# A change to a kernel

A Trainium2 kernel in raw Bass. Each change is traced through the code before it is run; then its result is given, and at the end why.

## The inputs

From the reference program:

~~~python
kernel_name = 'mk_prb_d1_jaxref_r4_2e98cc'
~~~

The reference program's inputs, by name, type and shape:

~~~text
L0_attn_x: float32 [4, 1024, 256]
L0_attn_Wq: float32 [256, 256]
L0_attn_bq: float32 [256]
L0_attn_Wk: float32 [256, 256]
L0_attn_bk: float32 [256]
L0_attn_Wv: float32 [256, 256]
L0_attn_bv: float32 [256]
L0_ffn_Wg: float32 [16, 256]
L0_ffn_We_gate: float32 [16, 128, 256]
L0_ffn_We_up: float32 [16, 128, 256]
L0_ffn_We_down: float32 [16, 256, 128]
L0_ffn_Ws_gate: float32 [512, 256]
L0_ffn_Ws_up: float32 [512, 256]
L0_ffn_Ws_down: float32 [256, 512]
L0_ffn_Wsg: float32 [1, 256]
~~~

## The kernel

This version passes the check below. Parts that the changes do not touch are left out, as marked.

~~~python
from contextlib import ExitStack
import numpy as np
import concourse.bass as bass
from concourse import mybir
F32 = mybir.dt.float32
F32R = mybir.dt.float32r
BF16 = mybir.dt.bfloat16
I32 = mybir.dt.int32
U32 = mybir.dt.uint32
ALU = mybir.AluOpType
ACT = mybir.ActivationFunctionType
X = mybir.AxisListType.X
P = 128
NB, NT, D = 4, 1024, 256
TILES = NB * NT // P
BT = NT // P
KD = D // P
NE, HID = 16, 128
SH = 512
SJ = SH // P
TOPK = 2
CT = 4
CHUNK = CT * P
NCH = TILES // CT
BLOCKS = TOPK * TILES + NE
PAIRS = BLOCKS // 2
RC = NE + 2
EPS = 1e-5
XR = 4
XF = 4
BANK = 512
HI, LO = 0, 1
PASSES = ((HI, HI), (HI, LO), (LO, HI))
def shape_constants():
    p = np.arange(P)
    col = np.arange(TILES * NE)
    j, e = p // NE, p % NE
    before = [(e[:, None] == col[None, :] % NE) & (P // NE * c + j[:, None] < col[None, :] // NE)
              for c in range(TILES * NE // P)]
    bf = np.concatenate([
        (p[:, None] < p[None, :]),
        np.ones((P, 2), bool),
        (e[:, None] == np.arange(NE)[None, :]),
        *before,
    ], axis=1).astype(np.float32)
    f = np.concatenate([
        np.eye(P, dtype=np.float32),
        np.tile(np.arange(NE, dtype=np.float32), (P, 1)),
        np.tile((np.arange(NE)[None, :] <= np.arange(NE)[:, None]).reshape(-1).astype(np.float32), (P, 1)),
        np.tile(np.arange(BLOCKS, dtype=np.float32), (P, 1)),
    ], axis=1)
    return f, bf
class Signal:
    def __init__(self, sem):
        self.sem, self.count = sem, 0
class Queue:
    def __init__(self):
        self.steps = []
    def __call__(self, waits, fn, signal=None, by=1):
        event = None
        if signal is not None:
            signal.count += by
            event = (signal, signal.count)
        self.steps.append(([w for w in waits if w is not None], fn, signal, by))
        return event
    def emit(self, engine):
        seen = {}
        for waits, fn, signal, by in self.steps:
            for s, value in waits:
                if seen.get(s, 0) < value:
                    engine.wait_ge(s.sem, value)
                    seen[s] = value
            ins = fn(engine)
            if signal is not None:
                ins.then_inc(signal.sem, by)
def build(nc, x, Wq, bq, Wk, bk, Wv, bv, Wg, We_gate, We_up, We_down, Ws_gate, Ws_up, Ws_down, Wsg,
          const_f, const_b, out):
    ctx = ExitStack()
    with ctx:
        top = [(nc.sbuf_base + 63) // 64 * 64]
        def region(nbytes):
            at = top[0]
            top[0] += (nbytes + 31) // 32 * 32
            assert top[0] <= nc.sbuf_usable_end, top[0]
            return at
        def at(name, off, shape, dt=F32):
            return nc.alloc_sbuf_tensor_at(name, shape, dt, offset=off)
        def own(name, shape, dt=F32):
            size = 4 if dt in (F32, F32R, I32, U32) else 2
            return at(name, region(size * int(np.prod(shape[1:]))), shape, dt)
        acc = own("acc", [P, TILES, D])
        EWC = 3 * D
        r_ew = region(NE * 2 * EWC * 4)
        r_w = region(24576)
        r_h = region(16384)
        r_xt = region(16384)
        r_xn = region(4096)
        r_st = region(6144)
# ... lines 99 to 101 left out
        stage_s = at("stage_s", r_h, [P, 3, 4 * D])
        xT = at("xT", r_xt, [P, 2, 2, KD, CHUNK], F32R)
        xn = at("xn", r_xn, [P, CT, D])
        stage_e = at("stage_e", r_st, [P, 2, 3 * D])
        xTf = at("xTf", r_ew + 4 * 2 * EWC * 4, [P, XF, BANK])
        xn_r = at("xn_r", r_ew + 6 * 2 * EWC * 4, [P, XF, 2, D])
        last_e = r_ew + (NE - 1) * 2 * EWC * 4
        cb_before = at("cb_before", last_e, [P, TILES * NE // P, TILES * NE], BF16)
# ... lines 110 to 112 left out
        top8 = at("top8", last_e3, [P, TILES, 8])
        idx8 = at("idx8", last_e3 + 1024, [P, TILES, 8], U32)
        hot = at("hot", last_e3 + 2048, [P, 3, TILES, NE], BF16)
        tot_b = at("tot_b", last_e3 + 5120, [P, TILES * NE // P, P], BF16)
        lg = at("lg", last_e3 - 2 * EWC * 4, [P, TILES, RC])
        blk_tmp = at("blk_tmp", last_e2, [P, BLOCKS, NE])
        xg = at("xg", r_xn, [P, XR, 2, D])
        xgT = at("xgT", r_xt, [P, 2, 2, 2 * KD * P], F32R)
        silg = at("silg", r_h, [P, 2, 2, HID])
        hg = at("hg", r_h + 2048, [P, 2, 2, HID])
        hgT = at("hgT", r_h + 4096, [P, 2, 2, 2 * P], F32R)
        yg = at("yg", r_h + 8192, [P, XR, 2, D])
        wqkv = at("wqkv", r_w, [P, 2, 3, KD, D], F32R)
        xbT = [at("xbT_hi", r_w + 12288, [P, KD, NT], F32R),
               at("xbT_lo", r_xt + 8192, [P, KD, NT], F32R)]
        xr = at("xr", r_w + 20480, [P, CT, D])
        qT = at("qT", r_ew, [P, 2, KD, NT], F32R)
        kT = at("kT", r_ew + 16384, [P, 2, 2, KD, NT], F32R)
        vv = at("vv", r_ew + 49152, [P, 2, 2, BT, D], F32R)
        pT = at("pT", r_ew + 81920, [P, 2, 2, NT], F32R)
        pr = at("pr", r_h, [P, 2, NT])
        vf = at("vf", r_h + 8192, [P, CT, D])
        ys = at("ys", r_xn, [P, 2, 2, D])
        cf = own("cf", [P, P + NE + NE * NE + BLOCKS])
        ident = cf[:, 0:P]
        iota_e = cf[:, P:P + NE]
        tri_e = cf[:, P + NE:P + NE + NE * NE]
        iota_b = cf[:, P + NE + NE * NE:]
        cb = own("cb", [P, P + 2 + NE], BF16)
        earlier = cb[:, 0:P]
        ones = cb[:, P:P + 1]
        same_e = cb[:, P + 2:P + 2 + NE]
        CB = P + 2 + NE
        router = own("router", [P, KD, RC])
        sil = own("sil", [P, 2, BANK])
        mv = own("mv", [P, TILES, 2])
        st6 = own("st6", [P, TILES, 6])
        var_q = own("var_q", [P, TILES])
        std0 = own("std0", [P, TILES])
        fetched = own("fetched", [P, 1])
        quot = own("quot", [P, TILES])
        negm = own("negm", [P, TILES])
        std1 = own("std1", [P, TILES])
        rstd = own("rstd", [P, TILES])
        ek = own("ek", [P, TOPK, TILES])
        gap = own("gap", [P, TILES])
        score = own("score", [P, 3, TILES])
        slotf = own("slotf", [P, TOPK, TILES])
        slot = own("slot", [P, TOPK, TILES], U32)
        nblk_i = own("nblk_i", [P, 2, NE], I32)
        nblk = own("nblk", [P, 3, NE])
        tri_tmp = slot_tmp
        blk_f = own("blk_f", [P, BLOCKS])
        blk_e = own("blk_e", [P, BLOCKS], I32)
        bqk = own("bqk", [P, 2, KD])
        bqs = own("bqs", [P, KD])
        bvb = own("bvb", [P, D])
        nmax = own("nmax", [P, 2])
        lsum = own("lsum", [P, 2])
        rsum = own("rsum", [P, 2])
        router_in = at("router_in", r_st, [P, D])
        stage_qkv = [at("stage_q", r_w + 20480, [P, KD, D]), at("stage_k", r_w + 22528, [P, KD, D]),
                     at("stage_v", r_xn + 2 * D * 4 * XR, [P, KD, D])]
        zero = at("zero", r_xt + 8192, [P, 2 * D * 2])
        ps = ctx.enter_context(nc.psum_tensor("ps", [P, 8, BANK], F32))
        xtab = nc.dram_tensor("xtab", (BLOCKS * P, D), F32, kind="Internal").ap()
        ytab = nc.dram_tensor("ytab", (BLOCKS * P, D), F32, kind="Internal").ap()
        def sig(name):
            return Signal(ctx.enter_context(nc.semaphore(name)))
        pe, act, dve, pool, sp = (Queue() for _ in range(5))
        x_t = x.rearrange("(i p) d -> p i d", p=P)
        out_t = out.rearrange("(i p) d -> p i d", p=P)
        s_cf, s_cb, s_ri = sig("const_f_loaded"), sig("const_b_loaded"), sig("router_loaded")
        s_x = [sig(f"x_loaded{c}") for c in range(NCH)]
        s_ss = [sig(f"shared_w_loaded{n}") for n in range(3)]
        s_bias = sig("bias_loaded")
        s_se = [sig(f"expert_w_loaded{n}") for n in range(2)]
        s_zero = sig("zero_made")
        s_zf = sig("table_zeroed")
        def load(q, dst, src, signal, waits=()):
            return q(waits, lambda e: e.dma_start(dst, src), signal, 16)
        def load_x(q, c):
            return load(q, acc[:, CT * c:CT * c + CT, :], x_t[:, CT * c:CT * c + CT, :], s_x[c])
        x_in = [load_x(sp, 0)]
        const_in = load(act, cf[:, :], const_f, s_cf)
        x_in += [load_x(act, 1)]
        x_in += [load_x(sp, c) for c in range(2, NCH)]
        router_zeroed = pool([], lambda e: e.memset(router_in[:, :], 0.0), sig("router_in_zeroed"))
        zero_made = pool([], lambda e: e.memset(zero[:, :], 0.0), s_zero)
        load(act, router_in[0:NE, :], Wg, s_ri, [router_zeroed])
        router_in_ev = load(act, router_in[NE:NE + 1, :], Wsg, s_ri)
        for n, w in enumerate((Ws_gate, Ws_up)):
            load(sp, stage_s[:, n, :].rearrange("p (r c) -> p r c", c=D),
                 w.rearrange("(r p) c -> p r c", p=P), s_ss[n])
        load(sp, stage_s[:, 2, :].rearrange("p (r c) -> p r c", c=SH),
             Ws_down.rearrange("(r p) c -> p r c", p=P), s_ss[2])
        load(sp, cb[:, :], const_b[:, 0:CB], s_cb)
        cb_in = load(sp, cb_before[:, :, :], const_b[:, CB:].rearrange("p (c n) -> p c n", n=TILES * NE), s_cb)
        for n, b in enumerate((bq, bk)):
            sp([], lambda e, n=n, b=b: e.dma_start(bqk[:, n, :], b.rearrange("(k p) -> p k", p=P),
                                                   allow_slow_non_contiguous=True), s_bias, 16)
        bias_in = load(sp, bvb[:, :], bass.AP(tensor=bv.tensor, offset=bv.offset, ap=[[0, P], [1, D]]), s_bias)
        def zero_table():
            zrows = 4 * P
            for n in range(BLOCKS * P // zrows):
                ev = load(sp, xtab[n * zrows:(n + 1) * zrows, :].rearrange("(p r) d -> p (r d)", p=P),
                          zero[:, :], s_zf, [zero_made])
            return ev
        a_hi, d_lo = sig("hi_written"), sig("lo_written")
        def split(src, hi, lo, waits, scale=None, bias=None, out_waits=()):
            if bias is not None:
                f = lambda e: e.activation(hi, src, ACT.Identity, bias=bias)
            elif scale is not None:
                f = lambda e: e.activation(hi, src, ACT.Copy, scale=scale)
            else:
                f = lambda e: e.activation(hi, src, ACT.Copy)
            hi_done = act([*waits, *out_waits], f, a_hi)
            hif = hi.bitcast(F32)
            if bias is not None:
                g = lambda e: e.scalar_tensor_tensor(out=lo, in0=src, scalar=bias, in1=hif,
                                                     op0=ALU.add, op1=ALU.subtract)
            elif scale is not None:
                g = lambda e: e.scalar_tensor_tensor(out=lo, in0=src, scalar=scale, in1=hif,
                                                     op0=ALU.mult, op1=ALU.subtract)
            else:
                g = lambda e: e.tensor_tensor(lo, src, hif, ALU.subtract)
            return dve([hi_done], g, d_lo)
        def product(dst, stationary, moving, waits, signal=None, steps=KD):
            n, total, ev = 0, steps * len(PASSES), None
            for k in range(steps):
                for a, b in PASSES:
                    last = n == total - 1
                    ev = pe(waits if n == 0 else [],
                            lambda e, a=a, b=b, k=k, n=n, last=last: e.matmul(
                                dst, stationary(a, k), moving(b, k), start=(n == 0), stop=last),
                            signal if last else None)
                    n += 1
            return ev
        def turn(dst, srcs, waits, signal):
            ev = None
            for n, s in enumerate(srcs):
                last = n == len(srcs) - 1
                ev = pe(waits if n == 0 else [],
                        lambda e, n=n, s=s: e.transpose(dst[:, n * P:(n + 1) * P], s, ident),
                        signal if last else None)
            return ev
        p_t = sig("transposed")
        t_free = [None] * 4
        t_banks = [0, 1, 2, 3]
        t_next = [0]
        def turn_bank():
            t_next[0] += 1
            return t_banks[t_next[0] % len(t_banks)]
        def turn_and_split(srcs, hi, lo, waits, scale=None, out_waits=()):
            b = turn_bank()
            n = len(srcs) * P
            ready = turn(ps[:, b, :], srcs, [*waits, t_free[b]], p_t)
            t_free[b] = split(ps[:, b, 0:n], hi, lo, [ready], scale=scale, out_waits=out_waits)
            return t_free[b]
        act([zero_made], lambda e: e.activation(fetched[:, :], zero[:, 0:1], ACT.Sqrt))
        p_r, a_r = sig("router_turned"), sig("router_copied")
        def turn_router():
            last = ps[:, 7, :]
            t = turn(last, [router_in[:, k * P:(k + 1) * P] for k in range(KD)], [const_in, router_in_ev], p_r)
            return act([t], lambda e: e.activation(
                router[:, :, :], last[:, 0:KD * P].rearrange("p (k n) -> p k n", k=KD)[:, :, 0:RC], ACT.Copy), a_r)
        d_st, d_mv, d_var, a_std = sig("stats"), sig("mean_var"), sig("var_eps"), sig("std")
        d_rec, d_std1, d_std2, d_rstd = sig("rec_std"), sig("std_a"), sig("std_b"), sig("rstd")
        d_xn, a_xn, d_negm = sig("normed"), sig("normed_a"), sig("neg_mean")
        rstd_ev, std_ev, negm_ev = [None] * NCH, [None] * NCH, [None] * NCH
        def stats(c):
            ts = slice(CT * c, CT * c + CT)
            for i in range(CT * c, CT * c + CT):
                s = dve([x_in[c]], lambda e, i=i: e.bn_stats(st6[:, i, :], acc[:, i, :]), d_st)
            for i in range(CT * c, CT * c + CT):
                m = dve([s], lambda e, i=i: e.bn_aggr(mv[:, i, :], st6[:, i, :]), d_mv)
            v = dve([m], lambda e: e.tensor_scalar(var_q[:, ts], mv[:, ts, 1], EPS, 0.25, ALU.add, ALU.mult), d_var)
            std_ev[c] = act([v], lambda e: e.activation(std0[:, ts], var_q[:, ts], ACT.Sqrt), a_std)
        def inverse_std(c):
            ts = slice(CT * c, CT * c + CT)
            r = dve([std_ev[c]], lambda e: e.reciprocal(quot[:, ts], std0[:, ts]), d_rec)
            r = dve([r], lambda e: e.tensor_tensor(quot[:, ts], quot[:, ts], var_q[:, ts], ALU.mult), d_std1)
            r = dve([r], lambda e: e.tensor_tensor(std1[:, ts], quot[:, ts], std0[:, ts], ALU.add), d_std2)
            rstd_ev[c] = dve([r], lambda e: e.reciprocal(rstd[:, ts], std1[:, ts]), d_rstd)
            negm_ev[c] = dve([rstd_ev[c]], lambda e: e.scalar_tensor_tensor(
                out=negm[:, ts], in0=mv[:, ts, 0], scalar=-1.0, in1=rstd[:, ts], op0=ALU.mult, op1=ALU.mult), d_negm)
        def norm(dst, src, i, waits, signal):
            return dve([rstd_ev[i // CT], *waits], lambda e: e.tensor_scalar(
                dst, src, mv[:, i, 0:1], rstd[:, i:i + 1], ALU.subtract, ALU.mult), signal)
        a_xf, p_lg, d_lg = sig("xTf_copied"), sig("logits"), sig("logits_copied")
        d_top, d_idx = sig("top_found"), sig("top_index_found")
        xn_free = [[] for _ in range(CT)]
        xnr_free = [None] * XF
        xf_free = [None] * XF
        xf_ready = {}
        QT = TILES // 4
        def tokens_turn(g):
            r, b = g % XF, turn_bank()
            i, j = 2 * g, 2 * g + 1
            by_v = norm(xn_r[:, r, 0, :], acc[:, i, :], i, [xnr_free[r]], d_xn)
            by_a = act([negm_ev[j // CT], xnr_free[r]], lambda e: e.activation(
                xn_r[:, r, 1, :], acc[:, j, :], ACT.Identity, bias=negm[:, j:j + 1], scale=rstd[:, j:j + 1]), a_xn)
            ready = turn(ps[:, b, :], [xn_r[:, r, n, k * P:(k + 1) * P] for n in range(2) for k in range(KD)],
                         [by_v, by_a, t_free[b]], p_t)
            xnr_free[r] = ready
            xf_ready[g] = act([ready, xf_free[r]], lambda e: e.activation(xTf[:, r, :], ps[:, b, :], ACT.Copy), a_xf)
            t_free[b] = xf_ready[g]
        def logits(g):
            r = g % XF
            for n, i in enumerate((2 * g, 2 * g + 1)):
                q = i // QT
                dst = ps[:, 4 + q, (i % QT) * RC:(i % QT + 1) * RC]
                for k in range(KD):
                    src = xTf[:, r, (n * KD + k) * P:(n * KD + k + 1) * P]
                    ev = pe([xf_ready[g], router_ready], lambda e, dst=dst, src=src, k=k: e.matmul(
                        dst, src, router[:, k, :], start=(k == 0), stop=(k == KD - 1)),
                        p_lg if (n, k) == (1, KD - 1) else None)
            xf_free[r] = ev
            return ev
        def best_experts(q, done):
            cp = dve([done], lambda e: e.tensor_copy(
                lg[:, q * QT:(q + 1) * QT, :], ps[:, 4 + q, 0:QT * RC].rearrange("p (t n) -> p t n", n=RC)), d_lg)
            for i in range(q * QT, (q + 1) * QT):
                m = dve([cp], lambda e, i=i: e.max(top8[:, i, :], lg[:, i, 0:NE]), d_top)
            for i in range(q * QT, (q + 1) * QT):
                n = dve([m], lambda e, i=i: e.max_index(idx8[:, i, :], top8[:, i, :], lg[:, i, 0:NE]), d_idx)
            return n
        def shared_weights(n):
            if n < 2 * KD:
                w, k = divmod(n, KD)
                srcs = [stage_s[:, w, r * D + k * P:r * D + (k + 1) * P] for r in range(SJ)]
            else:
                w = 2
                srcs = [stage_s[:, 2, r * SH + k * P:r * SH + (k + 1) * P]
                        for k in (2 * (n - 2 * KD), 2 * (n - 2 * KD) + 1) for r in range(KD)]
            cols = slice(n * BANK, (n + 1) * BANK)
            return turn_and_split(srcs, sw[:, HI, cols], sw[:, LO, cols], [const_in, (s_ss[w], 16)])
        stage_free = [None, None]
        ew_loaded, ew_ready = [None] * NE, [None] * NE
        def expert_load(x_):
            r = x_ % 2
            load(sp, stage_e[:, r, 0:D], We_gate[x_], s_se[r], [stage_free[r]])
            load(sp, stage_e[:, r, D:2 * D], We_up[x_], s_se[r])
            ew_loaded[x_] = load(sp, stage_e[:, r, 2 * D:3 * D].rearrange("p (r h) -> p r h", h=HID),
                                 We_down[x_].rearrange("(r p) h -> p r h", p=P), s_se[r])
        def expert_turn(x_, out_waits=()):
            r = x_ % 2
            srcs = [stage_e[:, r, n * D + k * P:n * D + (k + 1) * P] for k in range(KD) for n in range(2)]
            turn_and_split(srcs, ew[:, x_, HI, 0:2 * D], ew[:, x_, LO, 0:2 * D], [ew_loaded[x_]], out_waits=out_waits)
            srcs = [stage_e[:, r, 2 * D + n * P:2 * D + (n + 1) * P] for n in range(2)]
            ew_ready[x_] = turn_and_split(srcs, ew[:, x_, HI, 2 * D:], ew[:, x_, LO, 2 * D:], [], out_waits=out_waits)
            stage_free[r] = (p_t, p_t.count)
            if x_ + 2 < NE:
                expert_load(x_ + 2)
        stats(0)
        stats(1)
        inverse_std(0)
        for g in range(TILES // 2 + 1):
            if g < TILES // 2:
                tokens_turn(g)
                if g == 0:
                    router_ready = turn_router()
                    stage_free[:] = [router_ready] * 2
                    expert_load(0)
                    expert_load(1)
                    table_zeroed = zero_table()
                if g % 2 == 0 and g // 2 + 2 < NCH:
                    stats(g // 2 + 2)
                if g % 2 == 1 and g // 2 + 1 < NCH:
                    inverse_std(g // 2 + 1)
            if 8 <= g < 14:
                sw_all = shared_weights(g - 8)
            if g > 0:
                done = logits(g - 1)
                if 2 * g % QT == 0 and g < TILES // 2:
                    best_experts(2 * g // QT - 1, done)
        t_banks[:] = [0, 1]
        d_small = sig("routing_step")
        p_small = sig("routing_product")
        def small(waits, fn):
            last = (d_small, d_small.count) if d_small.count else None
            return dve([*waits, last], fn, d_small)
        def chosen():
            for k in range(TOPK):
                b = small([lg_ready], lambda e, k=k: e.tensor_copy(ek[:, k, :], idx8[:, :, k]))
            g = small([], lambda e: e.tensor_tensor(gap[:, :], top8[:, :, 0], top8[:, :, 1], ALU.subtract))
            for k in range(TOPK):
                c = small([b], lambda e, k=k: e.tensor_tensor(
                    hot[:, k, :, :], iota_e.unsqueeze(1).to_broadcast([P, TILES, NE]),
                    ek[:, k, :].unsqueeze(2).to_broadcast([P, TILES, NE]), ALU.is_equal))
            both = small([c], lambda e: e.tensor_tensor(hot[:, 2, :, :], hot[:, 0, :, :], hot[:, 1, :, :], ALU.add))
            a_sc = sig("scores")
            act([g], lambda e: e.activation(score[:, 0, :], gap[:, :], ACT.Sigmoid))
            act([], lambda e: e.activation(score[:, 1, :], gap[:, :], ACT.Sigmoid, scale=-1.0))
            scores_ready = act([lg_ready], lambda e: e.activation(score[:, 2, :], lg[:, :, NE], ACT.Sigmoid), a_sc)
            return both, scores_ready
        def ranks(both):
            per = P // NE
            for n in range(TILES // per):
                t = pe([both, cb_in], lambda e, n=n: e.matmul(
                    ps[:, 7, n:n + 1], hot[:, 2, n * per:(n + 1) * per, :], ones, start=True, stop=True),
                    p_small if n == TILES // per - 1 else None)
            tb = small([t], lambda e: e.tensor_copy(
                tot_b[:, :, :], ps[:, 7, 0:TILES // per].unsqueeze(2).to_broadcast([P, TILES // per, P])))
            pe([], lambda e: e.matmul(ps[:, 6, :], earlier, hot[:, 2, :, :], start=True, stop=False))
            for n in range(TILES // per):
                r = pe([tb], lambda e, n=n: e.matmul(ps[:, 6, :], tot_b[:, n, :], cb_before[:, n, :],
                                                     start=False, stop=(n == TILES // per - 1)))
            for n in range(TILES // per):
                r = pe([tb], lambda e, n=n: e.matmul(ps[:, 7, 16:16 + NE], tot_b[:, n, :], same_e,
                                                     start=(n == 0), stop=(n == TILES // per - 1)),
                       p_small if n == TILES // per - 1 else None)
            return r
        def slots(r):
            a = small([r], lambda e: e.tensor_scalar(nblk_i[:, 0, :], ps[:, 7, 16:16 + NE], float(P - 1), None, ALU.add))
            a = small([a], lambda e: e.tensor_scalar(nblk_i[:, 1, :], nblk_i[:, 0, :], 7, None, ALU.logical_shift_right))
            nb = small([a], lambda e: e.tensor_copy(nblk[:, 0, :], nblk_i[:, 1, :]))
            tt = slot_tmp[:, 0:NE, :]
            a = small([nb], lambda e: e.tensor_tensor(
                tt, tri_e.rearrange("p (a b) -> p a b", b=NE),
                nblk[:, 0, :].unsqueeze(1).to_broadcast([P, NE, NE]), ALU.mult))
            a = small([a], lambda e: e.tensor_reduce(nblk[:, 1, :], tt, X, ALU.add))
            a = small([a], lambda e: e.tensor_tensor(nblk[:, 2, :], nblk[:, 1, :], nblk[:, 0, :], ALU.subtract))
            s = small([a], lambda e: e.scalar_tensor_tensor(
                out=slot_tmp[:, :, :], in0=nblk[:, 2, :].unsqueeze(1).to_broadcast([P, TILES, NE]), scalar=float(P),
                in1=ps[:, 6, :].rearrange("p (t n) -> p t n", n=NE), op0=ALU.mult, op1=ALU.add))
            blk2 = blk_tmp[:, 0:TILES, :]
            for k in range(TOPK):
                m = small([s], lambda e, k=k: e.tensor_tensor(blk2, slot_tmp[:, :, :], hot[:, k, :, :], ALU.mult))
                m = small([m], lambda e, k=k: e.tensor_reduce(slotf[:, k, :], blk2, X, ALU.add))
            slots_ready = small([m], lambda e: e.tensor_copy(slot[:, :, :], slotf[:, :, :]))
            m = small([a, m], lambda e: e.tensor_tensor(
                blk_tmp[:, :, :], nblk[:, 1, :].unsqueeze(1).to_broadcast([P, BLOCKS, NE]),
                iota_b.unsqueeze(2).to_broadcast([P, BLOCKS, NE]), ALU.is_le))
            m = small([m], lambda e: e.tensor_reduce(blk_f[:, :], blk_tmp[:, :, :], X, ALU.add))
            blk_ready = small([m], lambda e: e.tensor_scalar(blk_e[:, :], blk_f[:, :], float(NE - 1), None, ALU.min))
            return slots_ready, blk_ready
        xT_ready = [None] * NCH
        xT_free = [None, table_zeroed]
        s_sc = [sig(f"scattered{n}") for n in range(CT)]
        def tokens_normed(c):
            for n in range(CT):
                i = CT * c + n
                normed = norm(xn[:, n, :], acc[:, i, :], i, xn_free[n], d_xn)
            return normed
        def tokens_in(c, normed):
            for k in range(KD):
                xT_ready[c] = turn_and_split(
                    [xn[:, n, k * P:(k + 1) * P] for n in range(CT)],
                    xT[:, c % 2, HI, k, :], xT[:, c % 2, LO, k, :], [normed],
                    out_waits=[xT_free[c % 2]])
            for n in range(CT):
                xn_free[n] = [(p_t, p_t.count)]
        def scatter(c, normed):
            for n in range(CT):
                i = CT * c + n
                for k in range(TOPK):
                    ev = pool([slots_ready, table_zeroed, normed], lambda e, i=i, n=n, k=k: e.indirect_dma_start(
                        out=xtab, out_offset=bass.IndirectOffsetOnAxis(ap=slot[:, k, i:i + 1], axis=0),
                        in_=xn[:, n, :], in_offset=None, bounds_check=BLOCKS * P - 1, oob_is_err=True),
                        s_sc[n], 16)
                xn_free[n].append(ev)
        p_g, p_u, a_sil, d_h, p_d, d_sh = (sig(n) for n in (
            "gate", "up", "silu", "hidden", "shared_down", "shared_added"))
        a_hh, d_hl = sig("hidden_hi"), sig("hidden_lo")
        h_free = [None, None]
        h_ready = [None] * SJ
        hT_free = [sw_all]
        turns = [0]
        def gate_up(c, j):
            r = turns[0] % 2
            turns[0] += 1
            bg, bu = 2 + 2 * r, 3 + 2 * r
            gcol = lambda b, k: sw[:, b, k * SH + j * P:k * SH + (j + 1) * P]
            ucol = lambda b, k: sw[:, b, (KD + k) * SH + j * P:(KD + k) * SH + (j + 1) * P]
            mov = lambda b, k: xT[:, c % 2, b, k, :]
            gate = product(ps[:, bg, :], gcol, mov, [xT_ready[c], sw_all, gu_free[r]], p_g)
            up = product(ps[:, bu, :], ucol, mov, [], p_u)
            if j == SJ - 1:
                xT_free[c % 2] = up
            s = act([gate, h_free[r]], lambda e: e.activation(sil[:, r, :], ps[:, bg, :], ACT.Silu), a_sil)
            h = dve([s, up], lambda e: e.tensor_tensor(sil[:, r, :], sil[:, r, :], ps[:, bu, :], ALU.mult), d_h)
            gu_free[r] = h
            return j, r, h
        def hidden(j, r, h):
            hi = act([h, hT_free[0]], lambda e: e.activation(hT[:, HI, j, :], sil[:, r, :], ACT.Copy), a_hh)
            h_ready[j] = dve([hi], lambda e: e.tensor_tensor(
                hT[:, LO, j, :], sil[:, r, :], hT[:, HI, j, :].bitcast(F32), ALU.subtract), d_hl)
            h_free[r] = h_ready[j]
        def down(c):
            for n in range(CT):
                b = 6 + n // 2
                st = lambda a, j, n=n: hT[:, a, j, n * P:(n + 1) * P]
                mo = lambda a, j: sw[:, a, 2 * KD * SH + j * D:2 * KD * SH + (j + 1) * D]
                done = product(ps[:, b, (n % 2) * D:(n % 2 + 1) * D], st, mo,
                               [h_ready[SJ - 1], down_free[n // 2]] if n % 2 == 0 else [], p_d, steps=SJ)
                if n % 2:
                    for m in (n - 1, n):
                        i = CT * c + m
                        down_free[n // 2] = dve(
                            [done, scores_ready, xT_ready[c]], lambda e, i=i, m=m, b=b: e.scalar_tensor_tensor(
                                out=acc[:, i, :], in0=ps[:, b, (m % 2) * D:(m % 2 + 1) * D],
                                scalar=score[:, 2, i:i + 1], in1=acc[:, i, :], op0=ALU.mult, op1=ALU.add), d_sh)
            hT_free[0] = done
        gu_free = [t_free[3], (d_lg, d_lg.count)]
        normed = tokens_normed(0)
        tokens_in(0, normed)
        lg_ready = best_experts(3, done)
        both, scores_ready = chosen()
        held = [gate_up(0, 0)]
        ranked = ranks(both)
        slots_ready, blk_ready = slots(ranked)
        down_free = [slots_ready, blk_ready]
        scatter(0, normed)
        late = list(range(NE))
        for c in range(NCH):
            for j in range(SJ):
                if (c, j) != (0, 0):
                    held.append(gate_up(c, j))
                if j == (0 if c else 2) and c + 1 < NCH:
                    normed = tokens_normed(c + 1)
                if j == 1 and c > 0:
                    down(c - 1)
                if j >= 1:
                    for h in held:
                        hidden(*h)
                    held = []
                if j == (1 if c else 3) and c + 1 < NCH:
                    tokens_in(c + 1, normed)
                    scatter(c + 1, normed)
                if j in (2, 3) and late:
                    x_ = late.pop(0)
                    expert_turn(x_, [blk_ready, scores_ready])
        all_scattered = [(s, s.count) for s in s_sc]
        s_xg = [sig(f"block_loaded{n}") for n in range(XR)]
        s_yg = [sig(f"block_stored{n}") for n in range(XR)]
        p_bt, p_bg, p_bh, p_by = (sig(n) for n in ("blk_turned", "blk_gate_up", "blk_h_turned", "blk_down"))
        a_bs, d_bh = sig("blk_silu"), sig("blk_hidden")
        q_by = [sig("blk_copied_v"), sig("blk_copied_a")]
        bt_free = list(t_free)
        xg_free = [(p_t, p_t.count)] * XR
        xgT_ready, h_done, hgT_ready = [None] * PAIRS, [None] * PAIRS, [None] * PAIRS
        xgT_free = [(p_u, p_u.count)] * 2
        ew_all = ew_ready[NE - 1]
        expert_of = {}
        def blk_load(b):
            q = b % XR
            return load(sp, xg[:, q, :, :], xtab[b * 2 * P:(b + 1) * 2 * P, :].rearrange("(n p) d -> p n d", p=P),
                        s_xg[q], [*all_scattered, xg_free[q]])
        def blk_turn(b, loaded):
            r, q = b % 2, b % XR
            t = turn(ps[:, r, :], [xg[:, q, n, k * P:(k + 1) * P] for n in range(2) for k in range(KD)],
                     [loaded, bt_free[r]], p_bt)
            xg_free[q] = t
            bt_free[r] = split(ps[:, r, :], xgT[:, r, HI, :], xgT[:, r, LO, :], [t], out_waits=[xgT_free[r]])
            xgT_ready[b] = bt_free[r]
        def read_experts(e, b):
            _, values = nc.values_load_multi_w_load_instructions(
                blk_e[0:1, 2 * b:2 * b + 4], engines=[mybir.EngineType.PE], min_val=0, max_val=NE - 1,
                skip_runtime_bounds_check_because="the chip clamps each block's expert to the last one")
            for n, value in enumerate(values):
                expert_of[2 * b + n] = value
        def weights(b, n, part, c0, width):
            return ew[:, bass.ds(expert_of[2 * b + n], 1), part, c0:c0 + width].rearrange("p a c -> p (a c)")
        def blk_gate_up(b):
            r = b % 2
            if b % 2 == 0:
                pe([blk_ready], lambda e: read_experts(e, b))
            for n in range(2):
                for q, (k, (a, w)) in enumerate([(k, pw) for k in range(KD) for pw in PASSES]):
                    last = q == KD * len(PASSES) - 1
                    done = pe([xgT_ready[b], ew_all, bg_free[r]], lambda e, n=n, k=k, a=a, w=w, q=q, last=last: e.matmul(
                        ps[:, 2 + r, n * D:(n + 1) * D], xgT[:, r, a, (n * KD + k) * P:(n * KD + k + 1) * P],
                        weights(b, n, w, k * 2 * HID, 2 * HID), start=(q == 0), stop=last), p_bg if last else None)
            xgT_free[r] = done
            gu = ps[:, 2 + r, :].rearrange("p (n c) -> p n c", n=2)
            s = act([done, silg_free[r]], lambda e: e.activation(silg[:, r, :, :], gu[:, :, 0:HID], ACT.Silu), a_bs)
            h = dve([s, hg_free[r]], lambda e: e.tensor_tensor(
                hg[:, r, :, :], silg[:, r, :, :], gu[:, :, HID:2 * HID], ALU.mult), d_bh)
            silg_free[r] = bg_free[r] = h_done[b] = h
        def blk_hidden(b):
            r = b % 2
            t = turn(ps[:, 4 + r, :], [hg[:, r, n, :] for n in range(2)], [h_done[b], bh_free[r]], p_bh)
            hg_free[r] = t
            bh_free[r] = split(ps[:, 4 + r, 0:2 * P], hgT[:, r, HI, :], hgT[:, r, LO, :], [t], out_waits=[hgT_free[r]])
            hgT_ready[b] = bh_free[r]
# ... lines 599 to 614 left out
        SCALE = float(D) ** -0.5
# ... lines 616 to 623 left out
        def attention_weights(n):
            b, ld = n % 2, wqkv_in[n]
            t = turn(ps[:, b, :], [stage_qkv[n][:, r, k * P:(k + 1) * P] for k in range(KD) for r in range(KD)],
                     [ld, bt_free[b]], p_bt)
            w_ready[n] = bt_free[b] = split(
                ps[:, b, :], wqkv[:, HI, n, :, :].rearrange("p k d -> p (k d)"),
                wqkv[:, LO, n, :, :].rearrange("p k d -> p (k d)"), [t], scale=SCALE if n == 0 else None)
            if n == 1:
                xr_free.append(t)
        def batch_load(b, u):
            i = b * BT + u * CT
            batch["loaded"] = load(sp, xr[:, :, :], x_t[:, i:i + CT, :], s_xr, xr_free)
        def batch_norm(b, u):
            for n in range(CT):
                batch["normed"] = norm(xr[:, n, :], xr[:, n, :], b * BT + u * CT + n, [batch["loaded"]], d_xr)
        def batch_tokens(b, u, banks, free):
            normed = batch["normed"]
            cols = slice(u * CHUNK, (u + 1) * CHUNK)
            evs = []
            for k in range(KD):
                t = turn(ps[:, banks[k], :], [xr[:, n, k * P:(k + 1) * P] for n in range(CT)],
                         [normed, *free[k]], p_xr)
                evs.append(split(ps[:, banks[k], :], xbT[HI][:, k, cols], xbT[LO][:, k, cols], [t],
                                 out_waits=batch["xbT_free"]))
            xr_free[:] = [t]
            batch["xbT_ready"] = evs[-1]
            return evs
        def first_tokens(u):
            bt_free[:] = batch_tokens(0, u, (0, 1), [[bt_free[0]], [bt_free[1]]])
# ... lines 653 to 685 left out
        ring = [0]
# ... lines 687 to 689 left out
        def ring_slot():
            r = ring[0] % 2
            ring[0] += 1
            return r, 2 * r
# ... lines 694 to 729 left out
        def unit(b, u):
            if u < 2:
                r, b0 = ring_slot()
                ring_free[r] = batch_tokens(b, u, (b0, b0 + 1), [ring_free[r], ring_free[r]])[-1:]
            else:
                heads(b, u)
# ... lines 736 to 774 left out
        def weigh(n):
            b, w = n // BT, n % 2
            done = product(ps[:, 6 + w, 0:D], lambda a, k: pT[:, w, a, k * P:(k + 1) * P],
                           lambda a, k: vv[:, b % 2, a, k, :], [pT_ready[n], v_ready[b], z_free[w]], p_pv, steps=BT)
            pv_done[n] = done
            z_free[w] = dve([done, rs_done[n], shared_done], lambda e: e.scalar_tensor_tensor(
                out=acc[:, n, :], in0=ps[:, 6 + w, 0:D], scalar=rsum[:, w:w + 1], in1=acc[:, n, :],
                op0=ALU.mult, op1=ALU.add), d_z)
            return z_free[w]
# ... lines 784 to 787 left out
        def gather(i):
            r = i % 2
            for k in range(TOPK):
                ev = pool([*y_stored, ys_free[r]], lambda e, k=k: e.indirect_dma_start(
                    out=ys[:, r, k, :], out_offset=None, in_=ytab,
                    in_offset=bass.IndirectOffsetOnAxis(ap=slot[:, k, i:i + 1], axis=0),
                    bounds_check=BLOCKS * P - 1, oob_is_err=True), s_ga[r], 16)
            return ev
        def finish(i, rows, added):
            r = i % 2
            for k in range(TOPK):
                added = dve([rows, added], lambda e, k=k: e.scalar_tensor_tensor(
                    out=acc[:, i, :], in0=ys[:, r, k, :], scalar=score[:, k, i:i + 1], in1=acc[:, i, :],
                    op0=ALU.mult, op1=ALU.add), d_moe)
            ys_free[r] = added
            return load(sp, out_t[:, i, :], acc[:, i, :], s_out, [added])
# ... lines 804 to 836 left out
_INS = ["L0_attn_x", "L0_attn_Wq", "L0_attn_bq", "L0_attn_Wk", "L0_attn_bk", "L0_attn_Wv", "L0_attn_bv",
        "L0_ffn_Wg", "L0_ffn_We_gate", "L0_ffn_We_up", "L0_ffn_We_down", "L0_ffn_Ws_gate", "L0_ffn_Ws_up",
        "L0_ffn_Ws_down", "L0_ffn_Wsg"]
def kernel(**inputs):
# ... lines 841 to 847 left out
    cf, cb = shape_constants()
    given += [("const_f", cf), ("const_b", cb.astype(ml_dtypes.bfloat16))]
    for name, a in given:
        arrays[f"in_{name}"] = a
        args.append(nc.dram_tensor(f"in_{name}", a.shape, mybir.dt.from_np(a.dtype), kind="ExternalInput").ap())
    args.append(nc.dram_tensor("out_0", (NB * NT, D), F32, kind="ExternalOutput").ap())
# ... lines 854 to 857 left out
~~~

## The check

Each version is built for the chip and then run in the instruction-level simulator with its race detector on. The run must end, and the outputs must be finite and agree with the reference within bounds. A version can fail by a data race, a semaphore race, a deadlock, NaN or inf, wrong values, a read of memory that it has not written, or a refusal by the build. The simulator fills memory that was never written with NaN and refuses most reads of bytes that still belong to an earlier tile.

## Change 1, to the kernel above

~~~diff
--- before.py
+++ after.py
@@ -48,6 +48,8 @@
         np.tile(np.arange(NE, dtype=np.float32), (P, 1)),
         np.tile((np.arange(NE)[None, :] <= np.arange(NE)[:, None]).reshape(-1).astype(np.float32), (P, 1)),
         np.tile(np.arange(BLOCKS, dtype=np.float32), (P, 1)),
+        (p[:, None] - P).astype(np.float32),
+        (p[:, None] + BLOCKS * P).astype(np.float32),
     ], axis=1)
     return f, bf
 class Signal:
@@ -133,11 +135,13 @@
         pr = at("pr", r_h, [P, 2, NT])
         vf = at("vf", r_h + 8192, [P, CT, D])
         ys = at("ys", r_xn, [P, 2, 2, D])
-        cf = own("cf", [P, P + NE + NE * NE + BLOCKS])
+        cf = own("cf", [P, P + NE + NE * NE + BLOCKS + 2])
         ident = cf[:, 0:P]
         iota_e = cf[:, P:P + NE]
         tri_e = cf[:, P + NE:P + NE + NE * NE]
-        iota_b = cf[:, P + NE + NE * NE:]
+        iota_b = cf[:, P + NE + NE * NE:P + NE + NE * NE + BLOCKS]
+        p_minus_p = cf[:, P + NE + NE * NE + BLOCKS:P + NE + NE * NE + BLOCKS + 1]
+        nowhere = cf[:, P + NE + NE * NE + BLOCKS + 1:]
         cb = own("cb", [P, P + 2 + NE], BF16)
         earlier = cb[:, 0:P]
         ones = cb[:, P:P + 1]
@@ -162,6 +166,8 @@
         nblk_i = own("nblk_i", [P, 2, NE], I32)
         nblk = own("nblk", [P, 3, NE])
         tri_tmp = slot_tmp
+        pad_tmp = own("pad_tmp", [P, 2, NE])
+        pad = own("pad", [P, NE], U32)
         blk_f = own("blk_f", [P, BLOCKS])
         blk_e = own("blk_e", [P, BLOCKS], I32)
         bqk = own("bqk", [P, 2, KD])
@@ -173,9 +179,10 @@
         router_in = at("router_in", r_st, [P, D])
         stage_qkv = [at("stage_q", r_w + 20480, [P, KD, D]), at("stage_k", r_w + 22528, [P, KD, D]),
                      at("stage_v", r_xn + 2 * D * 4 * XR, [P, KD, D])]
-        zero = at("zero", r_xt + 8192, [P, 2 * D * 2])
+        zero = own("zero", [P, D])
+        print("left", nc.sbuf_usable_end - top[0])
         ps = ctx.enter_context(nc.psum_tensor("ps", [P, 8, BANK], F32))
-        xtab = nc.dram_tensor("xtab", (BLOCKS * P, D), F32, kind="Internal").ap()
+        xtab = nc.dram_tensor("xtab", ((BLOCKS + 1) * P, D), F32, kind="Internal").ap()
         ytab = nc.dram_tensor("ytab", (BLOCKS * P, D), F32, kind="Internal").ap()
         def sig(name):
             return Signal(ctx.enter_context(nc.semaphore(name)))
@@ -212,12 +219,9 @@
             sp([], lambda e, n=n, b=b: e.dma_start(bqk[:, n, :], b.rearrange("(k p) -> p k", p=P),
                                                    allow_slow_non_contiguous=True), s_bias, 16)
         bias_in = load(sp, bvb[:, :], bass.AP(tensor=bv.tensor, offset=bv.offset, ap=[[0, P], [1, D]]), s_bias)
-        def zero_table():
-            zrows = 4 * P
-            for n in range(BLOCKS * P // zrows):
-                ev = load(sp, xtab[n * zrows:(n + 1) * zrows, :].rearrange("(p r) d -> p (r d)", p=P),
-                          zero[:, :], s_zf, [zero_made])
-            return ev
+        def zero_rest():
+            rest = xtab[TOPK * TILES * P:BLOCKS * P, :].rearrange("(p r) d -> p r d", p=P)
+            return load(sp, rest, zero[:, :].unsqueeze(1).to_broadcast([P, BLOCKS - TOPK * TILES, D]), s_zf, [zero_made])
         a_hi, d_lo = sig("hi_written"), sig("lo_written")
         def split(src, hi, lo, waits, scale=None, bias=None, out_waits=()):
             if bias is not None:
@@ -306,14 +310,17 @@
         xf_free = [None] * XF
         xf_ready = {}
         QT = TILES // 4
-        def tokens_turn(g):
-            r, b = g % XF, turn_bank()
-            i, j = 2 * g, 2 * g + 1
+        pair_normed = {}
+        def pair_norm(g):
+            r, i, j = g % XF, 2 * g, 2 * g + 1
             by_v = norm(xn_r[:, r, 0, :], acc[:, i, :], i, [xnr_free[r]], d_xn)
             by_a = act([negm_ev[j // CT], xnr_free[r]], lambda e: e.activation(
                 xn_r[:, r, 1, :], acc[:, j, :], ACT.Identity, bias=negm[:, j:j + 1], scale=rstd[:, j:j + 1]), a_xn)
+            pair_normed[g] = [by_v, by_a]
+        def pair_turn(g):
+            r, b = g % XF, turn_bank()
             ready = turn(ps[:, b, :], [xn_r[:, r, n, k * P:(k + 1) * P] for n in range(2) for k in range(KD)],
-                         [by_v, by_a, t_free[b]], p_t)
+                         [*pair_normed[g], t_free[b]], p_t)
             xnr_free[r] = ready
             xf_ready[g] = act([ready, xf_free[r]], lambda e: e.activation(xTf[:, r, :], ps[:, b, :], ACT.Copy), a_xf)
             t_free[b] = xf_ready[g]
@@ -367,19 +374,24 @@
         stats(0)
         stats(1)
         inverse_std(0)
+        pair_norm(0)
+        pair_norm(1)
+        inverse_std(1)
         for g in range(TILES // 2 + 1):
             if g < TILES // 2:
-                tokens_turn(g)
+                if g + 2 < TILES // 2:
+                    pair_norm(g + 2)
+                pair_turn(g)
                 if g == 0:
                     router_ready = turn_router()
                     stage_free[:] = [router_ready] * 2
                     expert_load(0)
                     expert_load(1)
-                    table_zeroed = zero_table()
+                    table_zeroed = zero_rest()
                 if g % 2 == 0 and g // 2 + 2 < NCH:
                     stats(g // 2 + 2)
-                if g % 2 == 1 and g // 2 + 1 < NCH:
-                    inverse_std(g // 2 + 1)
+                if g % 2 == 1 and g // 2 + 2 < NCH:
+                    inverse_std(g // 2 + 2)
             if 8 <= g < 14:
                 sw_all = shared_weights(g - 8)
             if g > 0:
@@ -441,37 +453,58 @@
                 m = small([s], lambda e, k=k: e.tensor_tensor(blk2, slot_tmp[:, :, :], hot[:, k, :, :], ALU.mult))
                 m = small([m], lambda e, k=k: e.tensor_reduce(slotf[:, k, :], blk2, X, ALU.add))
             slots_ready = small([m], lambda e: e.tensor_copy(slot[:, :, :], slotf[:, :, :]))
-            m = small([a, m], lambda e: e.tensor_tensor(
+            t = small([], lambda e: e.scalar_tensor_tensor(
+                out=pad_tmp[:, 0, :], in0=nblk[:, 0, :], scalar=-float(P), in1=ps[:, 7, 16:16 + NE],
+                op0=ALU.mult, op1=ALU.add))
+            t = small([], lambda e: e.tensor_scalar(pad_tmp[:, 0, :], pad_tmp[:, 0, :], p_minus_p, None, ALU.is_le))
+            t = small([], lambda e: e.tensor_scalar(
+                pad_tmp[:, 1, :], nblk[:, 1, :], float(P), -float((BLOCKS + 1) * P), ALU.mult, ALU.add))
+            t = small([], lambda e: e.tensor_tensor(pad_tmp[:, 0, :], pad_tmp[:, 0, :], pad_tmp[:, 1, :], ALU.mult))
+            pad_ready = small([], lambda e: e.tensor_scalar(pad[:, :], pad_tmp[:, 0, :], nowhere, None, ALU.add))
+            return slots_ready, pad_ready
+        def experts_of_blocks():
+            m = small([], lambda e: e.tensor_tensor(
                 blk_tmp[:, :, :], nblk[:, 1, :].unsqueeze(1).to_broadcast([P, BLOCKS, NE]),
                 iota_b.unsqueeze(2).to_broadcast([P, BLOCKS, NE]), ALU.is_le))
             m = small([m], lambda e: e.tensor_reduce(blk_f[:, :], blk_tmp[:, :, :], X, ALU.add))
             blk_ready = small([m], lambda e: e.tensor_scalar(blk_e[:, :], blk_f[:, :], float(NE - 1), None, ALU.min))
-            return slots_ready, blk_ready
+            return blk_ready
         xT_ready = [None] * NCH
-        xT_free = [None, table_zeroed]
-        s_sc = [sig(f"scattered{n}") for n in range(CT)]
+        xT_free = [None, None]
+        s_sc = [[sig(f"scattered{n}") for n in range(CT)], [sig(f"scattered_second{n}") for n in range(CT)]]
+        s_pad = sig("zeros_scattered")
+        xn_second = xn_r[:, 0:CT // 2, :, :].rearrange("p a b d -> p (a b) d")
         def tokens_normed(c):
+            dst, free = (xn_second, [xnr_free[0], xnr_free[1]]) if c == 1 else (xn, [])
             for n in range(CT):
                 i = CT * c + n
-                normed = norm(xn[:, n, :], acc[:, i, :], i, xn_free[n], d_xn)
+                normed = norm(dst[:, n, :], acc[:, i, :], i, free or xn_free[n], d_xn)
             return normed
         def tokens_in(c, normed):
+            src = xn_second if c == 1 else xn
             for k in range(KD):
                 xT_ready[c] = turn_and_split(
-                    [xn[:, n, k * P:(k + 1) * P] for n in range(CT)],
+                    [src[:, n, k * P:(k + 1) * P] for n in range(CT)],
                     xT[:, c % 2, HI, k, :], xT[:, c % 2, LO, k, :], [normed],
                     out_waits=[xT_free[c % 2]])
-            for n in range(CT):
-                xn_free[n] = [(p_t, p_t.count)]
+            if c != 1:
+                for n in range(CT):
+                    xn_free[n] = [(p_t, p_t.count)]
         def scatter(c, normed):
+            src = xn_second if c == 1 else xn
             for n in range(CT):
                 i = CT * c + n
                 for k in range(TOPK):
                     ev = pool([slots_ready, table_zeroed, normed], lambda e, i=i, n=n, k=k: e.indirect_dma_start(
                         out=xtab, out_offset=bass.IndirectOffsetOnAxis(ap=slot[:, k, i:i + 1], axis=0),
-                        in_=xn[:, n, :], in_offset=None, bounds_check=BLOCKS * P - 1, oob_is_err=True),
-                        s_sc[n], 16)
-                xn_free[n].append(ev)
+                        in_=src[:, n, :], in_offset=None, bounds_check=BLOCKS * P - 1, oob_is_err=True),
+                        s_sc[c == 1][n], 16)
+                if c != 1:
+                    xn_free[n].append(ev)
+        def scatter_zeros(x_):
+            pool([pad_ready], lambda e: e.indirect_dma_start(
+                out=xtab, out_offset=bass.IndirectOffsetOnAxis(ap=pad[:, x_:x_ + 1], axis=0),
+                in_=zero[:, :], in_offset=None, bounds_check=(BLOCKS + 1) * P - 1, oob_is_err=True), s_pad, 16)
         p_g, p_u, a_sil, d_h, p_d, d_sh = (sig(n) for n in (
             "gate", "up", "silu", "hidden", "shared_down", "shared_added"))
         a_hh, d_hl = sig("hidden_hi"), sig("hidden_lo")
@@ -521,29 +554,36 @@
         both, scores_ready = chosen()
         held = [gate_up(0, 0)]
         ranked = ranks(both)
-        slots_ready, blk_ready = slots(ranked)
-        down_free = [slots_ready, blk_ready]
+        slots_ready, pad_ready = slots(ranked)
+        down_free = [slots_ready, pad_ready]
         scatter(0, normed)
         late = list(range(NE))
+        second_scattered = []
         for c in range(NCH):
             for j in range(SJ):
                 if (c, j) != (0, 0):
                     held.append(gate_up(c, j))
-                if j == (0 if c else 2) and c + 1 < NCH:
+                if j == 0 and c + 1 < NCH:
                     normed = tokens_normed(c + 1)
                 if j == 1 and c > 0:
                     down(c - 1)
+                if (c, j) == (2, 2):
+                    second_scattered = [(s, s.count) for s in s_sc[1]]
                 if j >= 1:
                     for h in held:
                         hidden(*h)
                     held = []
-                if j == (1 if c else 3) and c + 1 < NCH:
+                if j == 1 and c + 1 < NCH:
                     tokens_in(c + 1, normed)
                     scatter(c + 1, normed)
-                if j in (2, 3) and late:
-                    x_ = late.pop(0)
-                    expert_turn(x_, [blk_ready, scores_ready])
-        all_scattered = [(s, s.count) for s in s_sc]
+                    if c < CT:
+                        for x_ in range(c * NE // CT, (c + 1) * NE // CT):
+                            scatter_zeros(x_)
+                if (c, j) == (0, 2):
+                    blk_ready = experts_of_blocks()
+                if j in (2, 3):
+                    expert_turn(late.pop(0), [blk_ready, scores_ready, *second_scattered])
+        all_scattered = [(s, s.count) for s in (*s_sc[0], *s_sc[1], s_pad)]
         s_xg = [sig(f"block_loaded{n}") for n in range(XR)]
         s_yg = [sig(f"block_stored{n}") for n in range(XR)]
         p_bt, p_bg, p_bh, p_by = (sig(n) for n in ("blk_turned", "blk_gate_up", "blk_h_turned", "blk_down"))
~~~

### Trace

1. The hunks, in order.
- `shape_constants`: two columns appended to `f`, `p - 128` and `p + 10240`.
- `cf` grows from 480 to 482 columns; `iota_b` gets an end; `p_minus_p` and `nowhere` are [P,1].
- New `pad_tmp` [P,2,16] and `pad` [P,16] U32.
- `zero` moves from `r_xt + 8192` to its own 1024 bytes; a print is added; `xtab` gets 81·128 rows.
- `zero_table` becomes `zero_rest`, over rows 8192 to 10239.
- `tokens_turn` splits into `pair_norm` and `pair_turn`, with norms two pairs ahead and `inverse_std` one chunk earlier.
- `slots` gains five pad steps; `experts_of_blocks` holds the block table.
- `xT_free[1]` is None; chunk 1 uses `xn_second`, inside `xn_r`; `s_sc` has two groups; `s_pad` and `scatter_zeros` are new.
- The main loop moves norms and turns, adds zero scatters and widens the waits of `expert_turn` and `all_scattered`.

2. Space. The regions are 32768 + 98304 + 24576 + 16384 + 16384 + 4096 + 6144 = 198656 bytes. `cf` 1952, `cb` 320, `router` 160 and `sil` 4096 give 205184. `mv` 256, `st6` 768, `var_q` and `std0` 256, `fetched` 32, and four of 128 give 207008. `ek`, `gap`, `score`, `slotf`, `slot` (1280) give 208288. `nblk_i` 128, `nblk` 192, `pad_tmp` 128, `pad` 64, `blk_f` and `blk_e` 640 give 209440. `bqk`, `bqs` 64, `bvb` 1024 and three small ones 96 give 210624; `zero` gives 211648. The Trainium skill's SBUF page puts about 208 KiB, 212992 bytes, as usable. That leaves 1344 less the base. Lines 99–101 and 110–112 are left out; the visible offsets are consistent with overlays there. The sum fits unless the base is large.

3. Constants. The `f` columns are 128 + 16 + 256 + 80 + 1 + 1 = 482, equal to `cf`, so `load(act, cf[:, :], const_f, s_cf)` matches. `p_minus_p` is column 480 and `nowhere` column 481. The DVE reads them after `lg_ready`, behind logits, behind `turn_router`, which waits `const_in`. Closed.

4. Does the norm pipeline use an event before it exists? Before the loop, pairs 0 and 1 use `rstd_ev[0]`; then `inverse_std(1)`. At g=0 `pair_norm(2)` takes tiles 4, 5 and `rstd_ev[1]`; `stats(2)` follows. At g=1 `pair_norm(3)` uses chunk 1, then `inverse_std(2)`. At g=2 `pair_norm(4)` uses chunk 2. At g=11 `inverse_std(7)` runs, with `stats(7)` from g=10; `pair_norm(14)` at g=12 follows it. Every event exists.

5. Slot reuse and cycles there. `pair_norm(g + 2)` uses slot (g+2)%4, last used by pair g−2, whose turn is already queued, and waits `xnr_free[r]`. ACT holds std(0), std(1), then pair norms 0, 1, 2; norm 2 waits `negm_ev[1]`, whose DVE step depends only on std(1), earlier on ACT. At g=1, `inverse_std(2)` waits a std queued behind `xTf` copy 0 and the router copy, both fed by PE steps needing only norms 0 and loads. There is no cycle.

6. Does removing the full zeroing leave NaN in `xtab`? Counts sum to 8192, so the sum of the rounded-up blocks is at least 64 and at most 80. Rows below 8192 lie in used blocks: each is a token slot or a pad. Rows from 8192 are covered by `rest`, 2048 rows as [128,16,256], with the source repeating `zero`; the DMA page permits a repeating source. So only padding rows below 8192 depend on the new scatter.

7. Pad arithmetic. `pad_tmp[0]` = count − 128·nblk, between −127 and 0. The test `<= p - 128` marks the last rows. For count 100, it gives −28, true for p ≥ 100. The index is 128·end − 10368 + p + 10240 = 128·end − 128 + p, the matching row of the last block. For count 0 or 128 the value 0 is above every p − 128, so nothing is marked. Unmarked partitions go to 10240 + p, at most 10367, which is `(BLOCKS + 1) * P - 1`. The U32 conversion is of exact non-negative integers. `ps[:, 7, 16:32]` holds counts on every partition, because `tot_b` is broadcast over the stationary columns. One PSUM input per instruction, and pointer scalars are fp32: legal.

8. Do the pad steps race on bank 7? Each `small([])` waits the previous `d_small`, so the in-place steps are ordered. `gate_up` uses banks 2–5 and turns use 0, 1. The next write of bank 7 is `down(0)`, waiting `down_free[1]` = `pad_ready`; bank 6 waits `slots_ready`, after its last read. Closed.

9. `zero` readers. The Pool memset raises `zero_made`; SP waits it before `zero_rest`; Pool waits `table_zeroed` in scatter(0) before any `scatter_zeros`. That carries both the fill of `zero` and the order against rows above 8192. The ACT read also waits `zero_made`. Moving `zero` frees `xT[1]`, so a None in `xT_free[1]` has no earlier user to protect.

10. `xn_second` is slots 0 and 1 of `xn_r`, 4096 bytes of expert 6. `tokens_normed(1)` waits `xnr_free[0]` and `[1]`, the turns of pairs 12 and 13. Who overwrites it later? Expert 6 is turned at (3, 2). `second_scattered` is taken at (2, 2), after scatter(1) at (0, 1), with each of four semaphores at 32. ACT waits those before the HI write and the DVE LO write waits ACT. The PE reads precede on the PE queue, and the split waits a later `p_t`. Ordered.

11. `xn` and its semaphores. `tokens_normed(2)` at (1, 0) waits `xn_free[n]`, holding the turn of chunk 0 and `s_sc[0][n]` at 32. Scatter(2) needs that norm, so no later increment can fill the wait at 32. Chunk 1 uses the other group. `s_pad` is waited once, at its total of 256. The DMA page's warning about DMAs sharing a semaphore does not bite at full totals.

12. Loop order. At (0, 0) norms of chunk 1; at (0, 1) turn and scatter; `blk_ready` is set at (0, 2) immediately before `expert_turn(0)`. DVE there has `gate_up`, `hidden` and then the block table, whose waits point backward. `late.pop(0)` runs 8·2 = 16 times. `tokens_in(2)` waits `xT_free[0]` from (0, 3). `down(1)` waits `xT_ready[1]`, after every norm read of its tiles. Experts 12 to 15 overwrite routing scratch only after `blk_ready`.

13. Are DRAM writes unordered? Token slots and marked padding rows are disjoint. The unmarked partitions are different: `scatter_zeros(0)` and `scatter_zeros(1)` both write row 10240 whenever their p = 0 is unmarked, with no wait between. Within one DMA the indices are unique, as the DMA page demands. Across DMAs, that page says two DMAs on one queue are not ordered, so this is a genuine unordered write-write pair. All writers put identical zeros there, and `blk_load` stops at block 79, so no value depends on it. Whether the race detector resolves indirect rows or exempts one Pool queue is not settled by the lines: the existing scatters also overlap in time, on disjoint rows.

14. Consumers. `blk_load` waits both scatter groups and `s_pad`, so all used blocks and padding are written first. `blk_down`, `heads`, `kernel`, `probs` and `scores` are partly left out; nothing printed ties them to a removed name.

15. Weighing. No cycle, stale event, index error or uninitialised row was found. The riskiest reuse is `xn_second`, closed by `*second_scattered`. The open risk is the overlapping dump rows, a possible B; a tight but sufficient space total comes next. The forecast is that the version passes, with the dump rows the likeliest way to be wrong.

Verdict before the run: it passes the check (chance of passing: 66 in 100).

### Result

The version failed with a data race.

~~~text
RaceCondition: Single-core race (core 0)
WRITE(xtab) without proper synchronization with prior op WRITE(xtab) that updates zeros_scattered to 16, but this WRITE only waited on zeros_scattered >= 0. Both are SDMA packets (numbered per (queue, engine) ring, over the whole run, in the order their producers registered them): prior is packet #16 on SWDGE queue 0 (qPoolDynamic) engine 0; current is packet #17 on SWDGE queue 0 (qPoolDynamic) engine 0: same ring (engine 0), but no packet from #16 up to (not including) #17 carries DMB or WB, and a bit on the later packet itself orders nothing before it. Remedy: DMB or WB on the earlier packet [cut]
Prior Instruction I-1554 :  PL DMACopy out=[dt.float32@xtab_set:[[256, 10368], [1, 256]]] in=[dt.float32@zero_118_set:[[256, 128], [1, 256]], dt.uint32@pad_105_set:[[16, 128], [1, 1]], R[Pool_val_10367_1552]] queue=qPoolDynamic mode=Copy oob_is_err=True cce_op=AluOpType.bypass single_packet=False ant_dge_precooked=False  update:S[zeros_scattered]+=16
Current Instruction I-1557 :  PL DMACopy out=[dt.float32@xtab_set:[[256, 10368], [1, 256]]] in=[dt.float32@zero_118_set:[[256, 128], [1, 256]], dt.uint32@pad_105_set+1:[[16, 128], [1, 1]], R[Pool_val_10367_1555]] queue=qPoolDynamic mode=Copy oob_is_err=True cce_op=AluOpType.bypass single_packet=False ant_dge_precooked=False  update:S[zeros_scattered]+=16
~~~

## Trying a fix

Step 13 found this fault: I-1554 and I-1557 are `scatter_zeros(0)` and `scatter_zeros(1)`, meeting in the dump rows from 10240. The current write waits `zeros_scattered >= 0`; it needs the prior's 16, so each zero scatter must wait for `s_pad` so far.

~~~diff
--- before.py
+++ after.py
@@ -503,5 +503,5 @@
                     xn_free[n].append(ev)
         def scatter_zeros(x_):
-            pool([pad_ready], lambda e: e.indirect_dma_start(
+            pool([pad_ready, (s_pad, s_pad.count)], lambda e: e.indirect_dma_start(
                 out=xtab, out_offset=bass.IndirectOffsetOnAxis(ap=pad[:, x_:x_ + 1], axis=0),
                 in_=zero[:, :], in_offset=None, bounds_check=(BLOCKS + 1) * P - 1, oob_is_err=True), s_pad, 16)
~~~

Each zero scatter now starts after every earlier one has landed; the first asks for 0, for which `emit` issues no wait. Each wait points backward on Pool, so no cycle arises, and no later increment can fill it. The total stays 256 and space is unchanged. Token scatters write other rows. A fault in a left-out line or in the `xn_second` reuse could still show, but the printed waits close that reuse, so passing is likely. Chance of passing: 87 in 100.

The patched version passed the check.

The run confirms that ordering the zero scatters clears the race and that no second fault showed; it was not run on a chip. The patch cures the fault, since all 16 of these DMAs name row 10240. It gives up their overlap with one another, and Pool issues later token scatters only after those waits. Separate dump rows per expert would be another mend, but `nowhere`, the constant subtracted in `pad_tmp[:, 1, :]`, the rows of `xtab` and the bounds check would have to change together. The run did not test the `xn_second` reuse alone.

## Why change 1 failed

Two DMA writes of the same bytes need a completion wait between them: by the Trainium skill's DMA page, neither a common queue nor a common engine orders them. Before the change, `zero_table` wrote distinct rows, and the token scatters waited `table_zeroed` and named distinct slots.

By the printed code, a chip would not give wrong results from this: both writers store the same zeros, and `blk_load` reads only rows below 10240.

The trace in hindsight. Step 13 reached the exact pair but left it open: "Whether the race detector resolves indirect rows or exempts one Pool queue is not settled by the lines". Step 15 carried it only as "a possible B". The check's own list names a data race as a failure, without regard to the values written.

The condition that it names, "whenever their p = 0 is unmarked", always holds: step 7's range, −127 to 0, never reaches the −128 that partition 0 needs, so the overlap is certain for all 16 experts. The existing scatters gave no cover, because their rows are disjoint, as that step itself notes. The chance of 66 was therefore too high.

To carry over. When several indirect DMAs send their unused entries to a shared dump row, work out whether two of them can name the same row with no wait between. Equal values and a common queue do not order the writes for this checker, even where nothing reads the row.
